# A change to a kernel

A Trainium2 kernel in Tile for eight cores. Each change is traced through the code before it is run; then its result is given, and at the end why.

## The inputs

From the reference program:

~~~python
kernel_name = 'mk_recurrent_d2_jaxref_r8_1ae5a8'
~~~

The reference program's inputs, by name, type and shape, before any split over the cores:

~~~text
L0_attn_x: bfloat16 [4, 1024, 256]
L0_attn_wq: bfloat16 [256, 256]
L0_attn_wk: bfloat16 [256, 256]
L0_attn_wv: bfloat16 [256, 256]
L0_attn_wo: bfloat16 [256, 256]
L0_ffn_w1: bfloat16 [704, 256]
L0_ffn_w2: bfloat16 [704, 256]
L0_ffn_w3: bfloat16 [256, 704]
L1_attn_W_attn: bfloat16 [256, 768]
L1_attn_b_attn: bfloat16 [768]
L1_attn_W_proj: bfloat16 [256, 256]
L1_attn_b_proj: bfloat16 [256]
L1_ffn_w_gate: bfloat16 [256, 1024]
L1_ffn_w_up: bfloat16 [256, 1024]
L1_ffn_w_down: bfloat16 [1024, 256]
~~~

## The kernel

This version passes the check below. Lines that stand in the diff are not repeated here, as marked.

~~~python
import numpy as np
import ml_dtypes
from concourse import bass, mybir
from concourse.libnrt import CoreAddress, logical_to_physical_core_id
from concourse.replica_groups import get_dma_mask_from_physical
AF = mybir.ActivationFunctionType
OP = mybir.AluOpType
AX = mybir.AxisListType
BF = mybir.dt.bfloat16
HF = mybir.dt.float16
F32 = mybir.dt.float32
I32 = mybir.dt.int32
ENG = mybir.EngineType
def input_shard_spec():
    return {}
def _peer(arm, rank):
    logical = arm.logical - arm.logical % 8 + rank
    phys = logical_to_physical_core_id(logical, arm.node_id_4)
    peer = CoreAddress.from_physical(phys)
    return peer.pnc, peer.rid, get_dma_mask_from_physical(arm.pa.phys, phys)
def kernel(tc, ins, outs):
    nc = tc.nc
    out = outs[0]
    with (
        tc.tile_pool(name="cst", bufs=1) as cst,
        tc.tile_pool(name="wk", bufs=2) as wk,
        tc.tile_pool(name="wk1", bufs=1) as wk1,
        tc.tile_pool(name="pp", bufs=4) as pp,
        tc.tile_pool(name="psS", bufs=2, space=bass.MemoryType.PSUM) as psS,
        tc.tile_pool(name="psO", bufs=2, space=bass.MemoryType.PSUM) as psO,
        tc.tile_pool(name="psM", bufs=2, space=bass.MemoryType.PSUM) as psM,
    ):
        K = _Kernel(tc, nc, ins, out, cst, wk, wk1, pp, psS, psO, psM)
        K.run()
class _Kernel:
    def __init__(self, tc, nc, ins, out, cst, wk, wk1, pp, psS, psO, psM):
        self.__dict__.update(locals())
    def T(self, shape, dt, name):
        return self.cst.tile(shape, dt, name=name)
    def misc(self, shape, dt=F32):
        return self.psM.tile(shape, dt, tag="m", name="m")
# ... lines 42 to 60 stand in the diff
        b = nc.sync.snap(pid // 2)
# ... lines 62 to 101 stand in the diff
            nc.vector.memset(t[64:128, 5, :], 0.0)
            src = ins["L0_ffn_" + nme]
            nc.sync.dma_start(out=t[:, 0:5, :], in_=src[0:640, :].rearrange("(o r) i -> r o i", r=128))
            nc.sync.dma_start(out=t[0:64, 5, :], in_=src[640:704, :])
            self.w12.append(t)
        self.w3 = T([128, 2, 704], BF, "r_w3")
        nc.sync.dma_start(out=self.w3[:], in_=ins["L0_ffn_w3"][:, :].rearrange("(o r) i -> r o i", r=128))
# ... lines 109 to 134 stand in the diff
        rs = self.wk.tile([128, n], F32, tag="rs" + tag, name="rs")
        for i, t in enumerate(tiles):
            nc.vector.bn_stats(st[:, i, :], t)
# ... lines 138 to 160 stand in the diff
        ps = self.misc([128, 512])
        nc.tensor.matmul(ps[:, 0:n], lhsT=self.ones32[:], rhs=sums[:], start=True, stop=True)
        g = self.T([128, n], F32, f"gam{n}")
        for i, c in enumerate(counts):
            nc.vector.tensor_scalar(
                out=g[:, i : i + 1], in0=ps[:, i : i + 1], scalar1=1.0 / c[0], scalar2=c[1], op0=OP.mult, op1=c[2]
            )
        th = self.T([128, 2, n], F32, f"th{n}")
        nc.vector.tensor_scalar(out=th[:, 0, :], in0=g[:], scalar1=0.5, scalar2=None, op0=OP.mult)
        nc.vector.tensor_scalar(out=th[:, 1, :], in0=g[:], scalar1=-0.5, scalar2=None, op0=OP.mult)
        return g, th
    def ternary(self, ap, th, i):
        nc, n = self.nc, ap.shape[1]
        a = self.wk1.tile([128, 1536], BF, tag="ta", name="ta")
        b = self.wk1.tile([128, 1536], BF, tag="tb", name="tb")
        nc.vector.tensor_scalar(out=a[:, :n], in0=ap, scalar1=th[:, 0, i : i + 1], scalar2=None, op0=OP.is_gt)
        nc.vector.tensor_scalar(out=b[:, :n], in0=ap, scalar1=th[:, 1, i : i + 1], scalar2=None, op0=OP.is_lt)
        nc.vector.tensor_tensor(out=ap, in0=a[:, :n], in1=b[:, :n], op=OP.subtract)
    def prep_l0_attn(self):
# ... lines 180 to 239 stand in the diff
                f = 3 * h + i
                n = min(128, 704 - 128 * f)
                for o in range(2):
                    nc.tensor.transpose(ps[0:n, i, 128 * o : 128 * o + 128], self.w3[:, o, 128 * f : 128 * f + n], self.ident[:])
            if h == 0:
                nc.vector.tensor_copy(self.w3T[:, 0:3, :], ps[:])
            else:
                nc.vector.tensor_copy(self.w3T[:, 3:5, :], ps[:, 0:2, :])
# ... lines 248 to 451 stand in the diff
                )
            kv = k[:].rearrange("p (a b) n -> p a b n", b=2)
            hi = self.wk1.tile([128, 2, 256], F32, tag="hi", name="hi")
            lo = self.wk1.tile([128, 2, 256], F32, tag="lo", name="lo")
            nc.vector.tensor_tensor(out=hi[:], in0=kv[:, :, 0, :], in1=kv[:, :, 1, :], op=OP.max)
            nc.vector.tensor_tensor(out=lo[:], in0=kv[:, :, 0, :], in1=kv[:, :, 1, :], op=OP.min)
            th = self.wk1.tile([128, 2, 256], F32, tag="thr", name="thr")
# ... lines 459 to 467 stand in the diff
                hf, j = divmod(i, 4)
# ... lines 469 to 517 stand in the diff
        for arm in self.tc.SwitchCoreId(engines=[ENG.Pool], n=128):
            me = arm.logical % 8
            if me != 0:
                pnc, rid, mask = _peer(arm, 0)
                cc.remote_dma(self.recv[ch][:, me, :, :], self.fo[ch][:], remote_sem=sem, pid=pnc, routing_id=rid, dma_engine_mask=mask)
# ... lines 523 to 530 stand in the diff
        ov = self.out[:, :, :].rearrange("b (t k q r) d -> k b q r t d", k=2, q=2, r=64)
        for r in range(8):
            src = self.fo[ch] if r == 0 else self.recv[ch][:, r, :, :]
            for k in range(2):
# ... lines 535 to 594 stand in the diff
~~~

## The check

Each version is built for the chip and then run in the instruction-level simulator with its race detector on. The run must end, and the outputs must be finite and agree with the reference within bounds. A version can fail by a data race, a semaphore race, a deadlock, NaN or inf, wrong values, a read of memory that it has not written, or a refusal by the build. The simulator fills memory that was never written with NaN and refuses most reads of bytes that still belong to an earlier tile. Tile gives a tile its slot at its first write; tiles of one tag take their slots in the order in which the code first writes them, while other ready work may be reordered; a deadlock over slots is found when the kernel is built.

## Change 1, to the kernel above

~~~diff
--- before.py
+++ after.py
@@ -42,19 +42,39 @@
     def run(self):
         nc, tc, T = self.nc, self.tc, self.T
         self.load_inputs()
-        self.oth1 = [T([128, 2, 256], HF, f"oth1_{c}") for c in range(2)]
+        self.XK = [[T([128, 2, 4, 2, 64], HF, f"xk{L}{c}") for c in range(2)] for L in range(2)]
+        self.xs = [T([128, 2, 4, 64], HF, f"xs{c}") for c in range(2)]
+        self.xr = [T([128, 2, 4, 64], HF, f"xr{c}") for c in range(2)]
         self.recv = [T([128, 8, 2, 256], BF, f"recv{c}") for c in range(2)]
+        self.mhalf = T([128, 8], F32, "mhalf")
+        nc.gpsimd.memset(self.mhalf[:], -0.5)
         for c in range(2):
-            nc.gpsimd.memset(self.recv[c][:], 0.0)
+            nc.gpsimd.memset(self.recv[c][:].rearrange("p a b c -> p (a b c)").bitcast(F32), 0.0)
         with tc.collective(
             replica_groups=[list(range(8))],
-            shared_outs=[t[:] for t in (*self.oth1, *self.recv)],
+            shared_outs=[self.xr[c][:] for c in range(2)] + [t[:] for t in self.recv],
             sems=4,
         ) as cc:
             self.cc = cc
             self.body()
+    def const(self, a, dt, name):
+        t = self.T(list(a.shape), dt, name)
+        return t, self.nc.inline_tensor(a, name="c_" + name)
     def load_inputs(self):
         nc, T, ins = self.nc, self.T, self.ins
+        bfd = ml_dtypes.bfloat16
+        self.wa = {}
+        for nme in ("wq", "wk", "wv", "wo"):
+            t = T([128, 2, 256], BF, "r_" + nme)
+            nc.scalar.dma_start(out=t[:], in_=ins["L0_attn_" + nme][:, :].rearrange("(o r) i -> r o i", r=128))
+            self.wa[nme] = t
+        self.ident, d = self.const(np.eye(128, dtype=bfd), BF, "ident")
+        nc.gpsimd.dma_start(out=self.ident[:], in_=d[:, :])
+        self.identh, d = self.const(np.eye(128, dtype=np.float16), HF, "identh")
+        nc.gpsimd.dma_start(out=self.identh[:], in_=d[:, :])
+        hm = (np.arange(128)[:, None] // 16 == np.arange(8)[None, :]).astype(np.float32)
+        self.hmask, d = self.const(hm, F32, "hmask")
+        nc.gpsimd.dma_start(out=self.hmask[:], in_=d[:, :])
         pid = nc.sync.partition_id()
         p = nc.sync.snap(pid % 2)
         q = nc.sync.snap(1 - p)
@@ -62,40 +82,20 @@
         xv = ins["L0_attn_x"][:, :, :].rearrange("b (t k q r) d -> k b q r t d", k=2, q=2, r=64)
         self.xo = T([128, 4, 256], BF, "xo")
         self.xt = T([128, 4, 256], BF, "xt")
-        for k in range(2):
-            nc.sync.dma_start(
-                out=self.xo[64 * k : 64 * k + 64, :, :],
-                in_=xv[k][bass.ds(b, 1), bass.ds(p, 1)].rearrange("b q r t d -> (b q r) t d"),
-            )
-        for k in range(2):
-            nc.sync.dma_start(
-                out=self.xt[64 * k : 64 * k + 64, :, :],
-                in_=xv[k][bass.ds(b, 1), bass.ds(q, 1)].rearrange("b q r t d -> (b q r) t d"),
-            )
-        ident = nc.inline_tensor(np.eye(128, dtype=ml_dtypes.bfloat16), name="c_ident")
+        for dst, who in ((self.xo, p), (self.xt, q)):
+            for k in range(2):
+                nc.sync.dma_start(
+                    out=dst[64 * k : 64 * k + 64, :, :],
+                    in_=xv[k][bass.ds(b, 1), bass.ds(who, 1)].rearrange("b q r t d -> (b q r) t d"),
+                )
         m = np.zeros((2, 128, 64), np.float32)
         tri = np.arange(64)[:, None] <= np.arange(64)[None, :]
         m[:, :64] = tri
         m[1, 64:] = 1.0
-        masks = nc.inline_tensor(m.astype(ml_dtypes.bfloat16), name="c_masks")
-        s = np.zeros((128, 4), np.float32)
-        for c in range(4):
-            s[32 * c + 16, c] = 1.0
-        sel = nc.inline_tensor(s.astype(ml_dtypes.bfloat16), name="c_sel")
-        self.ident = T([128, 128], BF, "ident")
-        self.identh = T([128, 128], HF, "identh")
+        m = ((m - 1.0) * 1e30).astype(bfd)
+        masks = nc.inline_tensor(m, name="c_masks")
         self.mask = T([128, 64], BF, "mask")
-        self.sel = T([128, 4], BF, "sel")
-        nc.scalar.dma_start(out=self.ident[:], in_=ident[:, :])
-        identh = nc.inline_tensor(np.eye(128, dtype=np.float16), name="c_identh")
-        nc.scalar.dma_start(out=self.identh[:], in_=identh[:, :])
-        self.wa = {}
-        for nme in ("wq", "wk", "wv", "wo"):
-            t = T([128, 2, 256], BF, "r_" + nme)
-            nc.scalar.dma_start(out=t[:], in_=ins["L0_attn_" + nme][:, :].rearrange("(o r) i -> r o i", r=128))
-            self.wa[nme] = t
         nc.sync.dma_start(out=self.mask[:], in_=masks[bass.ds(p, 1), :, :].rearrange("o k j -> (o k) j"))
-        nc.sync.dma_start(out=self.sel[:], in_=sel[:, :])
         self.w12 = []
         for nme in ("w1", "w2"):
             t = T([128, 6, 256], BF, "r_" + nme)
@@ -109,26 +109,25 @@
         W = ins["L1_attn_W_attn"]
         self.wattn = T([128, 2, 768], BF, "wattn")
         nc.sync.dma_start(out=self.wattn[:], in_=W[:, :].rearrange("(c r) o -> r c o", r=128))
-        self.bq1 = T([128, 2, 2], BF, "bq1")
-        self.wp = T([128, 4, 256], BF, "wp")
-        nc.vector.memset(self.wp[:], 0.0)
-        wpv = ins["L1_attn_W_proj"][:, :].rearrange("(g c d) o -> c d g o", g=4, c=4)
-        for c in range(4):
-            nc.sync.dma_start(out=self.wp[32 * c : 32 * c + 16, :, :], in_=wpv[c])
         self.wpn = T([128, 2, 256], BF, "wpn")
         nc.sync.dma_start(out=self.wpn[:], in_=ins["L1_attn_W_proj"][:, :].rearrange("(c r) o -> r c o", r=128))
         self.bias = T([128, 6], BF, "bias")
         with nc.allow_non_contiguous_dma(reason="bias column"):
             nc.sync.dma_start(out=self.bias[:], in_=ins["L1_attn_b_attn"][:].rearrange("(c r) -> r c", r=128))
-        self.bp = T([1, 256], BF, "bp")
-        nc.sync.dma_start(out=self.bp[:], in_=ins["L1_attn_b_proj"][:].rearrange("(o r) -> o r", o=1))
+        self.bp = T([128, 256], BF, "bp")
+        nc.sync.dma_start(out=self.bp[:], in_=ins["L1_attn_b_proj"][:].rearrange("(o r) -> o r", o=1).to_broadcast([128, 256]))
         self.wg = T([128, 2, 1024], BF, "wg")
         self.wu = T([128, 2, 1024], BF, "wu")
         nc.sync.dma_start(out=self.wg[:], in_=ins["L1_ffn_w_gate"][:, :].rearrange("(c r) o -> r c o", r=128))
         nc.sync.dma_start(out=self.wu[:], in_=ins["L1_ffn_w_up"][:, :].rearrange("(c r) o -> r c o", r=128))
         self.wd = T([128, 2, 4, 256], BF, "wd")
         nc.sync.dma_start(out=self.wd[:], in_=ins["L1_ffn_w_down"][:, :].rearrange("(f g j) o -> g f j o", f=2, j=4))
-    def layernorm(self, tiles, outs, tag):
+    def copy(self, eng, dst, src):
+        if eng == "s":
+            self.nc.scalar.activation(dst, src, AF.Identity)
+        else:
+            self.nc.vector.tensor_copy(dst, src)
+    def layernorm(self, tiles, outs, tag, act=False):
         nc, n = self.nc, len(tiles)
         st = self.wk.tile([128, n, 6], F32, tag="st" + tag, name="st")
         mv = self.wk.tile([128, n, 2], F32, tag="mv" + tag, name="mv")
@@ -138,23 +137,31 @@
             nc.vector.bn_aggr(mv[:, i, :], st[:, i, :])
         nc.vector.tensor_scalar(out=rs[:], in0=mv[:, :, 1], scalar1=1e-5, scalar2=None, op0=OP.add)
         nc.gpsimd.tensor_tensor(out=rs[:], in0=rs[:], in1=self.mhalf[:, 0:n], op=OP.pow)
+        if act:
+            nb = self.wk.tile([128, n], F32, tag="nb" + tag, name="nb")
+            nc.vector.scalar_tensor_tensor(out=nb[:], in0=mv[:, :, 0], scalar=-1.0, in1=rs[:], op0=OP.mult, op1=OP.mult)
         for i, t in enumerate(tiles):
-            nc.vector.tensor_scalar(
-                out=outs[i], in0=t, scalar1=mv[:, i, 0:1], scalar2=rs[:, i : i + 1], op0=OP.subtract, op1=OP.mult
-            )
-    def transpose_tok(self, src, dst):
-        nc = self.nc
-        ps = self.misc([128, 2, 256], HF)
+            if act and i % 2:
+                nc.scalar.activation(outs[i], t, AF.Identity, bias=nb[:, i : i + 1], scale=rs[:, i : i + 1])
+            else:
+                nc.vector.tensor_scalar(
+                    out=outs[i], in0=t, scalar1=mv[:, i, 0:1], scalar2=rs[:, i : i + 1], op0=OP.subtract, op1=OP.mult
+                )
+    def transpose_tok(self, src, dst, eng):
+        nc = self.nc
+        ps = self.misc([128, 2, 4, 64], HF)
         for i in range(2):
             for c in range(2):
-                nc.tensor.transpose(ps[:, c, 128 * i : 128 * i + 128], src[i][:, 128 * c : 128 * c + 128], self.identh[:])
-        nc.vector.tensor_copy(dst, ps[:])
+                nc.tensor.transpose(
+                    ps[:, c, 2 * i : 2 * i + 2, :].rearrange("p k r -> p (k r)"), src[i][:, 128 * c : 128 * c + 128], self.identh[:]
+                )
+        self.copy(eng, dst, ps[:])
     def absmean(self, tiles, counts):
         nc, n = self.nc, len(tiles)
         sums = self.wk.tile([128, n], F32, tag=f"as{n}", name="as")
         for i, (ap, use_act) in enumerate(tiles):
             if use_act:
-                junk = self.wk1.tile([128, 1536], BF, tag="junk", name="junk")
+                junk = self.wk1.tile([128, 1536], BF, tag="ta", name="junk")
                 nc.scalar.activation(junk[:, : ap.shape[1]], ap, AF.Abs, accum_out=sums[:, i : i + 1])
             else:
                 nc.vector.tensor_reduce(out=sums[:, i : i + 1], in_=ap, axis=AX.X, op=OP.add, apply_absolute_value=True)
@@ -180,60 +187,38 @@
         nc, T = self.nc, self.T
         fl = lambda t: t[:].rearrange("p a b -> p (a b)")
         cnt = (65536.0, 1e-5, OP.max)
-        self.gam_a, th = self.absmean([(fl(self.wa[k]), i % 2 == 1) for i, k in enumerate(("wq", "wk", "wv", "wo"))], [cnt] * 4)
+        names = ("wq", "wk", "wv", "wo")
+        self.gam_a, th = self.absmean([(fl(self.wa[k]), i % 2 == 1) for i, k in enumerate(names)], [cnt] * 4)
         self.gqk = T([128, 1], F32, "gqk")
         nc.vector.tensor_tensor(out=self.gqk[:], in0=self.gam_a[:, 0:1], in1=self.gam_a[:, 1:2], op=OP.mult)
         self.go4 = T([128, 1], F32, "go4")
         nc.vector.tensor_scalar(out=self.go4[:], in0=self.gam_a[:, 3:4], scalar1=0.25, scalar2=None, op0=OP.mult)
-        for i, k in enumerate(("wq", "wk", "wv", "wo")):
+        self.wT = {}
+        for i, k in enumerate(names):
             self.ternary(fl(self.wa[k]), th, i)
-        self.wkT = T([128, 2, 256], BF, "wkT")
-        self.wvT = T([128, 2, 256], BF, "wvT")
-        for k, dst in (("wq", None), ("wk", self.wkT), ("wv", self.wvT)):
+            dst = T([128, 2, 256], BF, k + "T")
             ps = self.misc([128, 2, 256], BF)
             for c in range(2):
                 for o in range(2):
                     nc.tensor.transpose(ps[:, c, 128 * o : 128 * o + 128], self.wa[k][:, o, 128 * c : 128 * c + 128], self.ident[:])
-            if dst is not None:
-                nc.vector.tensor_copy(dst[:], ps[:])
-            else:
-                for c in range(2):
-                    for e in range(2):
-                        nc.vector.tensor_copy(
-                            self.wqe[0][:, c, e, :, e, :],
-                            ps[:, c, :].rearrange("p (a e d) -> p a e d", e=2, d=16)[:, :, e, :],
-                        )
-        wop = T([128, 2, 16, 32], BF, "wop")
-        nc.gpsimd.memset(wop[:], 0.0)
-        nc.gpsimd.tensor_copy(wop[:, :, :, 0:16], self.wa["wo"][:].rearrange("p o (h d) -> p o h d", d=16))
-        self.woT = T([128, 4, 256], BF, "woT")
-        for g2 in range(2):
-            ps = self.misc([128, 2, 256], BF)
-            for i in range(2):
-                g = 2 * g2 + i
-                for o in range(2):
-                    nc.tensor.transpose(
-                        ps[:, i, 128 * o : 128 * o + 128],
-                        wop[:, o, 4 * g : 4 * g + 4, :].rearrange("p h d -> p (h d)"),
-                        self.ident[:],
-                    )
-            nc.vector.tensor_copy(self.woT[:, 2 * g2 : 2 * g2 + 2, :], ps[:])
+            self.copy("s" if i < 3 else "v", dst[:], ps[:])
+            self.wT[k] = dst
     def prep_l0_ffn(self):
         nc, T = self.nc, self.T
         fl = lambda t: t[:].rearrange("p a b -> p (a b)")
         cnt = (704.0 * 256.0, 1e-8, OP.add)
         _, th = self.absmean([(fl(self.w12[0]), True), (fl(self.w12[1]), True), (fl(self.w3), True)], [cnt] * 3)
-        self.ternary(fl(self.w12[0]), th, 0)
-        self.ternary(fl(self.w12[1]), th, 1)
-        self.ternary(fl(self.w3), th, 2)
         self.w12T = [T([128, 2, 768], BF, f"w{k}T") for k in (1, 2)]
         for k in range(2):
+            self.ternary(fl(self.w12[k]), th, k)
             for c in range(2):
                 ps = self.misc([128, 768], BF)
                 for o in range(6):
                     nc.tensor.transpose(ps[:, 128 * o : 128 * o + 128], self.w12[k][:, o, 128 * c : 128 * c + 128], self.ident[:])
                 nc.vector.tensor_copy(self.w12T[k][:, c, :], ps[:])
+        self.ternary(fl(self.w3), th, 2)
         self.w3T = T([128, 6, 256], BF, "w3T")
+        nc.gpsimd.memset(self.w3T[64:128, 5, :], 0.0)
         for h in range(2):
             ps = self.misc([128, 3, 256], BF)
             for i in range(3):
@@ -248,204 +233,194 @@
                 nc.vector.tensor_copy(self.w3T[0:64, 5, :], ps[0:64, 2, :])
     def prep_l1(self):
         nc, T = self.nc, self.T
+        self.b1 = T([128, 6], F32, "b1")
+        nc.gpsimd.tensor_copy(self.b1[:], self.bias[:])
+        bvb = T([128, 2, 128], BF, "bvb")
         for c in range(2):
-            for e in range(2):
-                nc.gpsimd.tensor_copy(
-                    self.wqe[1][:, c, e, :, e, :],
-                    self.wattn[:, c, 0:256].rearrange("p (a e d) -> p a e d", e=2, d=16)[:, :, e, :],
+            nc.gpsimd.tensor_copy(bvb[:, c, :], self.bias[:, 4 + c : 5 + c].to_broadcast([128, 128]))
+        ps = self.misc([128, 256])
+        for c in range(2):
+            nc.tensor.matmul(ps[:], lhsT=bvb[:, c, :], rhs=self.wpn[:, c, :], start=c == 0, stop=c == 1)
+        self.bb4 = T([128, 256], F32, "bb4")
+        nc.vector.tensor_tensor(out=self.bb4[:], in0=ps[:], in1=self.bp[:], op=OP.add)
+        nc.vector.tensor_scalar(out=self.bb4[:], in0=self.bb4[:], scalar1=0.25, scalar2=None, op0=OP.mult)
+    def w_of(self, L, k):
+        if L == 0:
+            return self.wT[("wq", "wk", "wv")[k]][:]
+        return self.wattn[:, :, 256 * k : 256 * k + 256]
+    def proj_q(self, L, ch):
+        nc = self.nc
+        w, x = self.w_of(L, 0), self.XK[L][ch]
+        ps = self.misc([128, 2, 256])
+        for hp in range(2):
+            for c in range(2):
+                nc.tensor.matmul(ps[:, hp, :], lhsT=w[:, c, 128 * hp : 128 * hp + 128], rhs=x[:, c, :, 0, :], start=c == 0, stop=c == 1)
+        qs = self.wk.tile([128, 2, 256], HF, tag="qs", name="qs")
+        if L == 0:
+            nc.vector.tensor_scalar(out=qs[:], in0=ps[:], scalar1=self.gqk[:], scalar2=None, op0=OP.mult)
+        else:
+            for hp in range(2):
+                nc.vector.tensor_scalar(out=qs[:, hp, :], in0=ps[:, hp, :], scalar1=self.b1[:, hp : hp + 1], scalar2=None, op0=OP.add)
+        qp = [self.wk1.tile([128, 8, 256], HF, tag=f"qp{ch}{hp}", name="qp") for hp in range(2)]
+        for hp in range(2):
+            for h in range(8):
+                nc.vector.tensor_scalar(out=qp[hp][:, h, :], in0=qs[:, hp, :], scalar1=self.hmask[:, h : h + 1], scalar2=None, op0=OP.mult)
+        self.QP[L][ch] = qp
+    def proj_k(self, L, ch, eng):
+        nc = self.nc
+        w, x = self.w_of(L, 1), self.XK[L][ch]
+        for hp in range(2):
+            ps = self.misc([128, 512])
+            for c in range(2):
+                nc.tensor.matmul(
+                    ps[:], lhsT=w[:, c, 128 * hp : 128 * hp + 128], rhs=x[:, c, :, :, :].rearrange("p k s r -> p (k s r)"),
+                    start=c == 0, stop=c == 1,
                 )
-        self.b1 = T([128, 6], F32, "b1")
-        nc.vector.tensor_copy(self.b1[:], self.bias[:])
-        self.bqe = T([128, 2, 2], F32, "bqe")
-        for hp in range(2):
-            for e in range(2):
-                nc.vector.tensor_tensor(
-                    out=self.bqe[:, hp, e : e + 1], in0=self.b1[:, hp : hp + 1], in1=self.par[:, e : e + 1], op=OP.mult
-                )
-        ps = self.misc([128, 512])
-        for c in range(2):
-            nc.tensor.matmul(ps[0:1, 0:256], lhsT=self.bias[:, 4 + c : 5 + c], rhs=self.wpn[:, c, :], start=c == 0, stop=c == 1)
-        bb = T([1, 256], BF, "bb")
-        nc.vector.tensor_tensor(out=bb[:], in0=ps[0:1, 0:256], in1=self.bp[:], op=OP.add)
-        nc.sync.dma_start(out=self.wp[16:17, 0, :], in_=bb[:])
-    def proj_q(self, L, xo, ch):
-        nc = self.nc
-        for hp in range(2):
-            ps = self.misc([128, 2, 256])
-            for e in range(2):
-                for c in range(2):
-                    w = self.wqe[L][:, c, e, 4 * hp : 4 * hp + 4, :, :].rearrange("p a e d -> p (a e d)")
-                    nc.tensor.matmul(ps[:, e, :], lhsT=w, rhs=xo[:, c, :], start=c == 0, stop=c == 1)
-            dst = self.QT[L][:, hp, :, 256 * ch : 256 * ch + 256]
+            dst = self.KT[L][:, hp, 512 * ch : 512 * ch + 512]
             if L == 0:
-                nc.vector.tensor_scalar(out=dst, in0=ps[:], scalar1=self.gqk[:], scalar2=None, op0=OP.mult)
+                self.copy(eng, dst, ps[:])
+            elif eng == "s":
+                nc.scalar.activation(dst, ps[:], AF.Identity, bias=self.b1[:, 2 + hp : 3 + hp])
             else:
-                for e in range(2):
-                    nc.vector.tensor_scalar(out=dst[:, e, :], in0=ps[:, e, :], scalar1=self.bqe[:, hp, e : e + 1], scalar2=None, op0=OP.add)
-    def proj_k(self, L, xo, xt, ch):
-        nc = self.nc
-        for hp in range(2):
-            ps = self.misc([128, 2, 256])
-            for s, x in enumerate((xo, xt)):
-                for c in range(2):
-                    if L == 0:
-                        w = self.wkT[:, c, 128 * hp : 128 * hp + 128]
-                    else:
-                        w = self.wattn[:, c, 256 + 128 * hp : 384 + 128 * hp]
-                    nc.tensor.matmul(ps[:, s, :], lhsT=w, rhs=x[:, c, :], start=c == 0, stop=c == 1)
-            src = ps[:].rearrange("p s (k r) -> p k s r", r=64)
-            dst = self.KT[L][:, hp, 4 * ch : 4 * ch + 4, :, :]
-            if L == 0:
-                nc.vector.tensor_copy(dst, src)
-            else:
-                nc.vector.tensor_scalar(out=dst, in0=src, scalar1=self.b1[:, 2 + hp : 3 + hp], scalar2=None, op0=OP.add)
-    def proj_v(self, L, xo, xt, ch):
-        nc = self.nc
+                nc.vector.tensor_scalar(out=dst, in0=ps[:], scalar1=self.b1[:, 2 + hp : 3 + hp], scalar2=None, op0=OP.add)
+    def proj_v(self, L, ch, eng):
+        nc = self.nc
+        w, x = self.w_of(L, 2), self.XK[L][ch]
         for k2 in range(2):
             ps = self.misc([128, 2, 256])
             for i in range(2):
                 k = 2 * k2 + i
-                for s, x in enumerate((xo, xt)):
-                    for c in range(2):
-                        w = self.wvT[:, c, :] if L == 0 else self.wattn[:, c, 512:768]
-                        nc.tensor.matmul(
-                            ps[64 * s : 64 * s + 64, i, :], lhsT=x[:, c, 64 * k : 64 * k + 64], rhs=w, start=c == 0, stop=c == 1
-                        )
+                for c in range(2):
+                    nc.tensor.matmul(
+                        ps[:, i, :], lhsT=x[:, c, k, :, :].rearrange("p s r -> p (s r)"), rhs=w[:, c, :], start=c == 0, stop=c == 1
+                    )
             kb = 4 * ch + 2 * k2
             dst = self.VA[L][:, kb : kb + 2, :, 0:16]
             src = ps[:].rearrange("p i (h d) -> p i h d", d=16)
             if L == 0:
-                nc.vector.tensor_scalar(out=dst, in0=src, scalar1=self.gam_a[:, 2:3], scalar2=None, op0=OP.mult)
+                if eng == "s":
+                    nc.scalar.activation(dst, src, AF.Identity, scale=self.gam_a[:, 2:3])
+                else:
+                    nc.vector.tensor_scalar(out=dst, in0=src, scalar1=self.gam_a[:, 2:3], scalar2=None, op0=OP.mult)
             else:
-                nc.vector.tensor_copy(dst, src)
-    def attention(self, L, ch):
+                self.copy(eng, dst, src)
+    def attention(self, L, ch, hp):
         nc = self.nc
         if ch == 0:
-            units = [[(0, 0, 256, True)], [(1, 64, 192, True)], [(2, 128, 128, True), (3, 192, 64, True)]]
+            units = [[(0, 0, 256, 0)]]
         else:
-            units = [[(k, 0, 256, k == 4)] for k in range(5)]
-            units += [[(5, 64, 192, True)], [(6, 128, 128, True), (7, 192, 64, True)]]
-        last = units[-1][-1][0]
-        obs = []
-        for g in range(4):
-            hp, s2 = divmod(g, 2)
-            o = self.psO.tile([128, 256], F32, tag="o", name="o")
+            units = [[(k, 0, 256, 0)] for k in range(5)]
+        b = 4 * ch
+        units += [[(b + 1, 64, 192, 64)], [(b + 2, 128, 128, 128), (b + 3, 192, 64, 64)]]
+        last = [4 * ch + 1, 4 * ch + 3]
+        o = self.psO.tile([128, 2, 8, 17], F32, tag="o", name="o")
+        first = True
+        for g in range(2):
             for u in units:
-                s = self.psS.tile([128, 2, 512], F32, tag="s", name="s")
-                pt = self.pp.tile([128, 2, 512], BF, tag="p", name="p")
-                w = sum(x[2] for x in u)
-                off = 0
-                for kb, q0, n, _ in u:
-                    for e in range(2):
-                        for r in range(2):
-                            a = 32 * (2 * s2 + r)
+                s = self.psS.tile([128, 4, 256], F32, tag="s", name="s")
+                c0 = u[-1][3]
+                if c0:
+                    pt = self.PD[self.pd_i % len(self.PD)]
+                    self.pd_i += 1
+                else:
+                    pt = self.pp.tile([128, 4, 256], BF, tag="p", name="p")
+                for kb, q0, n, col in u:
+                    diag = kb >= 4 * ch
+                    for h in range(4):
+                        nc.tensor.matmul(
+                            s[:, h, col : col + n],
+                            lhsT=self.KT[L][:, hp, 128 * kb : 128 * kb + 128],
+                            rhs=self.QP[L][ch][hp][:, 4 * g + h, q0 : q0 + n],
+                            start=h % 2 == 0 and kb == u[0][0],
+                            stop=h % 2 == 1 and not diag,
+                        )
+                    if diag:
+                        for h2 in range(2):
                             nc.tensor.matmul(
-                                s[:, r, 2 * off + e * n : 2 * off + e * n + n],
-                                lhsT=self.KT[L][a : a + 32, hp, kb, :, :].rearrange("p s r -> p (s r)"),
-                                rhs=self.QT[L][a : a + 32, hp, e, 256 * ch + q0 : 256 * ch + q0 + n],
-                                start=True,
-                                stop=True,
+                                s[:, 2 * h2 : 2 * h2 + 2, col : col + 64],
+                                lhsT=self.ident[:],
+                                rhs=self.mask[:].unsqueeze(1).to_broadcast([128, 2, 64]),
+                                start=False,
+                                stop=kb == u[-1][0],
                             )
-                    off += n
-                nc.scalar.activation(pt[:, :, 0 : 2 * w], s[:, :, 0 : 2 * w], AF.Exp, scale=0.25)
-                off = 0
-                for kb, q0, n, diag in u:
-                    pv = pt[:, :, 2 * off : 2 * off + 2 * n].rearrange("p r (e n) -> p r e n", e=2)
-                    if diag:
-                        for r in range(2):
-                            blk = pv[:, r, :, 0:64]
-                            nc.gpsimd.tensor_tensor(
-                                out=blk, in0=blk, in1=self.mask[:].unsqueeze(1).to_broadcast([128, 2, 64]), op=OP.mult
+                nc.scalar.activation(pt[:, :, c0:256], s[:, :, c0:256], AF.Exp, scale=0.25)
+                for kb, q0, n, col in u:
+                    for tt in range(2):
+                        if q0 >= 128 * (tt + 1):
+                            continue
+                        a = col - q0 + 128 * tt if n >= 128 else 0
+                        for h in range(4):
+                            nc.tensor.matmul(
+                                o[:, tt, 4 * g + h, :],
+                                lhsT=pt[:, h, a : a + 128],
+                                rhs=self.VA[L][:, kb, 8 * hp + 4 * g + h, 0:17],
+                                start=first,
+                                stop=kb == last[1] and g == 1 and h == 3,
                             )
-                    for c in range(4):
-                        nc.tensor.matmul(
-                            o[32 * c : 32 * c + 32, q0 : q0 + n],
-                            lhsT=self.VA[L][:, kb, 4 * g + c, :],
-                            rhs=pv[:, c // 2, c % 2, :],
-                            start=kb == 0,
-                            stop=kb == last,
-                        )
-                    off += n
-            ob = self.wk.tile([128, 256], BF, tag=f"ob{g}", name="ob")
-            nc.vector.tensor_copy(ob[:], o[:])
-            obs.append(ob)
-        return obs
-    def finish(self, obs, wo, emit):
-        nc = self.nc
-        sm = self.misc([128, 2, 16])
-        for g in range(4):
-            for tt in range(2):
-                nc.tensor.matmul(
-                    sm[:, tt, 4 * g : 4 * g + 4], lhsT=obs[g][:, 128 * tt : 128 * tt + 128], rhs=self.sel[:], start=True, stop=True
-                )
-        rec = self.wk.tile([128, 2, 16], F32, tag="rec", name="rec")
-        nc.vector.reciprocal(rec[:], sm[:])
-        rb = self.wk1.tile([128, 2, 16, 32], BF, tag="rb", name="rb")
-        nc.vector.tensor_copy(rb[:], rec[:].unsqueeze(3).to_broadcast([128, 2, 16, 32]))
-        ons = []
-        for g in range(4):
-            r = self.misc([128, 256])
-            for tt in range(2):
-                nc.tensor.matmul(
-                    r[:, 128 * tt : 128 * tt + 128],
-                    lhsT=rb[:, tt, 4 * g : 4 * g + 4, :].rearrange("p h d -> p (h d)"),
-                    rhs=self.ident[:],
-                    start=True,
-                    stop=True,
-                )
-            on = self.wk.tile([128, 256], BF, tag=f"on{g}", name="on")
-            nc.vector.tensor_tensor(out=on[:], in0=obs[g][:], in1=r[:], op=OP.mult)
-            ons.append(on)
+                            first = False
+        idx = (2 * L + ch) * 2 + hp
+        nc.vector.tensor_copy(self.SM[:, idx, :, :], o[:, :, :, 16])
+        rec = self.wk.tile([128, 2, 8], F32, tag="rec", name="rec")
+        nc.vector.reciprocal(rec[:], self.SM[:, idx, :, :])
+        on = self.wk.tile([128, 2, 8, 16], BF, tag="on", name="on")
+        nc.vector.tensor_tensor(
+            out=on[:], in0=o[:, :, :, 0:16], in1=rec[:].unsqueeze(3).to_broadcast([128, 2, 8, 16]), op=OP.mult
+        )
+        ps = self.misc([128, 2, 128], BF)
         for tt in range(2):
-            y = self.misc([128, 256])
-            for g in range(4):
-                nc.tensor.matmul(y[:], lhsT=ons[g][:, 128 * tt : 128 * tt + 128], rhs=wo[:, g, :], start=g == 0, stop=g == 3)
-            emit(tt, y)
+            nc.tensor.transpose(ps[:, tt, :], on[:, tt, :, :].rearrange("p h d -> p (h d)"), self.ident[:])
+        ot = self.wk.tile([128, 2, 128], BF, tag=f"ot{hp}", name="ot")
+        nc.vector.tensor_copy(ot[:], ps[:])
+        return ot
+    def project(self, ots, w, emit):
+        nc = self.nc
+        y = self.misc([128, 2, 256])
+        for tt in range(2):
+            for c in range(2):
+                nc.tensor.matmul(y[:, tt, :], lhsT=ots[c][:, tt, :], rhs=w[:, c, :], start=c == 0, stop=c == 1)
+            emit(tt, y[:, tt, :])
     def gate(self, dst, ps):
         nc = self.nc
         t = self.wk.tile([128, 256], F32, tag="gt", name="gt")
         nc.scalar.activation(t[:], ps, AF.Tanh, scale=0.25)
         nc.vector.scalar_tensor_tensor(out=dst, in0=t[:], scalar=1.0, in1=ps, op0=OP.add, op1=OP.mult)
-    def ffn0(self, xo, ch):
-        nc = self.nc
+    def ffn0(self, ch):
+        nc = self.nc
+        x = self.XK[0][ch]
         h = self.wk.tile([128, 6, 256], BF, tag="h0", name="h0")
         for f in range(6):
-            n = min(128, 704 - 128 * f)
             ps = self.misc([128, 2, 256])
             for k in range(2):
                 for c in range(2):
                     nc.tensor.matmul(
-                        ps[0:n, k, :], lhsT=self.w12T[k][:, c, 128 * f : 128 * f + n], rhs=xo[:, c, :], start=c == 0, stop=c == 1
+                        ps[:, k, :], lhsT=self.w12T[k][:, c, 128 * f : 128 * f + 128], rhs=x[:, c, :, 0, :], start=c == 0, stop=c == 1
                     )
             t = self.wk.tile([128, 256], F32, tag="t0", name="t0")
-            nc.scalar.activation(t[0:n, :], ps[0:n, 0, :], AF.Tanh, scale=0.5)
-            nc.vector.scalar_tensor_tensor(out=h[0:n, f, :], in0=t[0:n, :], scalar=1.0, in1=ps[0:n, 1, :], op0=OP.add, op1=OP.mult)
+            nc.scalar.activation(t[:], ps[:, 0, :], AF.Tanh, scale=0.5)
+            nc.vector.scalar_tensor_tensor(out=h[:, f, :], in0=t[:], scalar=1.0, in1=ps[:, 1, :], op0=OP.add, op1=OP.mult)
         for tt in range(2):
             ps = self.misc([128, 256])
             for f in range(6):
-                n = min(128, 704 - 128 * f)
-                nc.tensor.matmul(
-                    ps[:], lhsT=h[0:n, f, 128 * tt : 128 * tt + 128], rhs=self.w3T[0:n, f, :], start=f == 0, stop=f == 5
-                )
+                nc.tensor.matmul(ps[:], lhsT=h[:, f, 128 * tt : 128 * tt + 128], rhs=self.w3T[:, f, :], start=f == 0, stop=f == 5)
             self.gate(self.gu[0][:, 2 * ch + tt, :], ps[:])
-    def ffn1(self, xo, ch):
-        nc = self.nc
+    def ffn1(self, ch):
+        nc = self.nc
+        x = self.XK[1][ch]
         hs = self.wk.tile([128, 2, 4, 256], BF, tag="hs", name="hs")
         for hf in range(2):
             h = self.wk.tile([128, 4, 256], F32, tag="h1", name="h1")
+            k = self.wk1.tile([128, 4, 256], F32, tag="k1", name="k1")
             for j in range(4):
                 ps = self.misc([128, 2, 256])
-                for k, w in enumerate((self.wg, self.wu)):
+                for kk, w in enumerate((self.wg, self.wu)):
                     for c in range(2):
                         wv = w[:, c, 512 * hf : 512 * hf + 512].rearrange("p (g j) -> p j g", j=4)[:, j, :]
-                        nc.tensor.matmul(ps[:, k, :], lhsT=wv, rhs=xo[:, c, :], start=c == 0, stop=c == 1)
+                        nc.tensor.matmul(ps[:, kk, :], lhsT=wv, rhs=x[:, c, :, 0, :], start=c == 0, stop=c == 1)
                 t = self.wk.tile([128, 256], F32, tag="t1", name="t1")
                 nc.scalar.activation(t[:], ps[:, 0, :], AF.Tanh, scale=0.5)
                 a = self.wk.tile([128, 256], F32, tag="a1", name="a1")
                 nc.vector.scalar_tensor_tensor(out=a[:], in0=t[:], scalar=1.0, in1=ps[:, 0, :], op0=OP.add, op1=OP.mult)
                 nc.vector.tensor_tensor(out=h[:, j, :], in0=a[:], in1=ps[:, 1, :], op=OP.mult)
-            k = self.wk1.tile([128, 4, 256], F32, tag="k1", name="k1")
-            for j in range(4):
                 nc.vector.tensor_scalar(
                     out=k[:, j, :].bitcast(I32), in0=h[:, j, :].bitcast(I32), scalar1=0x7FFFFFFC, scalar2=3 - j,
                     op0=OP.bitwise_and, op1=OP.bitwise_or,
@@ -459,9 +434,9 @@
             nc.vector.tensor_tensor(out=th[:, 0, :], in0=hi[:, 0, :], in1=hi[:, 1, :], op=OP.min)
             nc.vector.tensor_tensor(out=th[:, 1, :], in0=lo[:, 0, :], in1=lo[:, 1, :], op=OP.max)
             nc.vector.tensor_tensor(out=th[:, 0, :], in0=th[:, 0, :], in1=th[:, 1, :], op=OP.max)
-            m = self.wk1.tile([128, 4, 256], BF, tag="m1", name="m1")
-            nc.vector.tensor_tensor(out=m[:], in0=k[:], in1=th[:, 0:1, :].to_broadcast([128, 4, 256]), op=OP.is_ge)
-            nc.vector.tensor_tensor(out=hs[:, hf, :, :], in0=h[:], in1=m[:], op=OP.mult)
+            nc.vector.tensor_tensor(out=k[:], in0=k[:], in1=th[:, 0:1, :].to_broadcast([128, 4, 256]), op=OP.is_ge)
+            for j in range(4):
+                nc.gpsimd.tensor_tensor(out=hs[:, hf, j, :], in0=h[:, j, :], in1=k[:, j, :], op=OP.mult)
         for tt in range(2):
             ps = self.misc([128, 256])
             for i in range(8):
@@ -469,49 +444,36 @@
                 nc.tensor.matmul(
                     ps[:], lhsT=hs[:, hf, j, 128 * tt : 128 * tt + 128], rhs=self.wd[:, hf, j, :], start=i == 0, stop=i == 7
                 )
-            self.gate(self.gu[1][:, 2 * ch + tt, :], ps[:])
+            t = 2 * ch + tt
+            self.gate(self.gu[1][:, t, :], ps[:])
+            b = self.wk.tile([128, 256], F32, tag="bg", name="bg")
+            nc.gpsimd.tensor_tensor(out=b[:], in0=self.gu[1][:, t, :], in1=self.bb4[:], op=OP.mult)
+            nc.gpsimd.tensor_tensor(out=self.x1[:, t, :], in0=self.x1[:, t, :], in1=b[:], op=OP.add)
     def consts(self):
         nc, T = self.nc, self.T
-        self.mhalf = T([128, 8], F32, "mhalf")
-        nc.gpsimd.memset(self.mhalf[:], -0.5)
         self.ones32 = T([128, 128], F32, "ones32")
         nc.gpsimd.memset(self.ones32[:], 1.0)
-        self.wqe, self.QT, self.KT, self.VA, self.gu = [], [], [], [], []
+        self.QP, self.KT, self.VA, self.gu = [[None] * 2, [None] * 2], [], [], []
         for L in range(2):
-            w = T([128, 2, 2, 8, 2, 16], BF, f"wqe{L}")
-            nc.gpsimd.memset(w[:], 0.0)
-            self.wqe.append(w)
-            self.QT.append(T([128, 2, 2, 512], HF, f"QT{L}"))
-            self.KT.append(T([128, 2, 8, 2, 64], HF, f"KT{L}"))
-            v = T([128, 8, 16, 32], BF, f"VA{L}")
-            nc.gpsimd.memset(v[:, :, :, 16:32], 0.0)
+            self.KT.append(T([128, 2, 1024], HF, f"KT{L}"))
+            v = T([128, 8, 16, 18], BF, f"VA{L}")
             nc.gpsimd.memset(v[:, :, :, 16:17], 1.0)
             self.VA.append(v)
             self.gu.append(T([128, 4, 256], F32, f"gu{L}"))
-        par = np.zeros((128, 2), np.float32)
-        par[:, 0] = (np.arange(128) // 16) % 2 == 0
-        par[:, 1] = 1 - par[:, 0]
-        pd = nc.inline_tensor(par, name="c_par")
-        self.par = T([128, 2], F32, "par")
-        nc.sync.dma_start(out=self.par[:], in_=pd[:, :])
+        self.PD = [T([128, 4, 256], BF, f"pd{i}") for i in range(4)]
+        for t in self.PD:
+            nc.gpsimd.memset(t[:, :, 0:64], 0.0)
+        self.pd_i = 0
+        self.SM = T([128, 8, 2, 8], F32, "SM")
         self.x1 = T([128, 4, 256], F32, "x1")
-        self.xn1 = [T([128, 2, 256], HF, f"xn1_{c}") for c in range(2)]
-        self.xnT = [[T([128, 2, 256], HF, f"xnT{s}{c}") for c in range(2)] for s in range(2)]
         self.fo = [T([128, 2, 256], BF, f"fo{c}") for c in range(2)]
-    def send(self, dst, src, sem, rank_of):
-        for arm in self.tc.SwitchCoreId(engines=[ENG.Pool], n=128):
-            me = arm.logical % 8
-            to = rank_of(me)
-            if to is not None:
-                pnc, rid, mask = _peer(arm, to)
-                self.cc.remote_dma(dst(me), src, remote_sem=sem, pid=pnc, routing_id=rid, dma_engine_mask=mask)
     def exchange(self, ch):
         cc = self.cc
         sem = cc.sems[ch]
         for arm in self.tc.SwitchCoreId(engines=[ENG.Pool], n=128):
             pnc, rid, mask = _peer(arm, (arm.logical % 8) ^ 1)
-            cc.remote_dma(self.oth1[ch][:], self.xn1[ch][:], remote_sem=sem, pid=pnc, routing_id=rid, dma_engine_mask=mask)
-            cc.wait_inc(sem, bin(mask).count("1"), acquire=[self.oth1[ch][:]])
+            cc.remote_dma(self.xr[ch][:], self.xs[ch][:], remote_sem=sem, pid=pnc, routing_id=rid, dma_engine_mask=mask)
+            cc.wait_inc(sem, bin(mask).count("1"), acquire=[self.xr[ch][:]])
     def collect(self, ch):
         nc, cc = self.nc, self.cc
         sem = cc.sems[2 + ch]
@@ -523,8 +485,6 @@
             else:
                 cnt = 0
                 for r in range(1, 8):
-                    pnc, rid, _ = _peer(arm, r)
-                    src = [k for k in range(128) if k // 8 == int(arm) // 8]
                     phys = logical_to_physical_core_id(arm.logical - arm.logical % 8 + r, arm.node_id_4)
                     cnt += bin(get_dma_mask_from_physical(phys, arm.pa.phys)).count("1")
                 cc.wait_inc(sem, cnt, acquire=[self.recv[ch][:]])
@@ -535,60 +495,62 @@
                 eng = nc.sync if k == 0 else nc.scalar
                 eng.dma_start(out=ov[k, r // 2, r % 2, :, 2 * ch : 2 * ch + 2, :], in_=src[64 * k : 64 * k + 64, :, :])
     def body(self):
-        nc = self.nc
         self.consts()
         xb = [[self.T([128, 256], HF, f"xb{s}{i}") for i in range(4)] for s in range(2)]
-        self.layernorm(
-            [self.xo[:, i, :] for i in range(4)] + [self.xt[:, i, :] for i in range(4)],
-            [xb[0][i][:] for i in range(4)] + [xb[1][i][:] for i in range(4)],
-            "0",
-        )
-        self.prep_l0_attn()
-        for ch in range(2):
+        for c in range(2):
+            self.layernorm(
+                [x[:, 2 * c + i, :] for x in (self.xo, self.xt) for i in range(2)],
+                [xb[s][2 * c + i][:] for s in range(2) for i in range(2)],
+                f"0{c}", act=True,
+            )
+            if c == 0:
+                self.prep_l0_attn()
             for s in range(2):
-                self.transpose_tok([xb[s][2 * ch][:], xb[s][2 * ch + 1][:]], self.xnT[s][ch][:])
-        for ch in range(2):
-            self.proj_k(0, self.xnT[0][ch], self.xnT[1][ch], ch)
-            self.proj_q(0, self.xnT[0][ch], ch)
-            self.proj_v(0, self.xnT[0][ch], self.xnT[1][ch], ch)
-        obs = self.attention(0, 0)
+                self.transpose_tok([xb[s][2 * c][:], xb[s][2 * c + 1][:]], self.XK[0][c][:, :, :, s, :], "v" if s else "s")
+            self.proj_k(0, c, "s" if c == 0 else "v")
+            self.proj_q(0, c)
+            self.proj_v(0, c, "s" if c == 0 else "v")
+        a = [self.attention(0, 0, hp) for hp in range(2)]
         self.prep_l0_ffn()
         self.prep_l1()
-        for ch in range(2):
-            self.ffn0(self.xnT[0][ch], ch)
-        obs2 = self.attention(0, 1)
-        self.l0_end(obs, 0)
+        self.ffn0(0)
+        b = [self.attention(0, 1, 0)]
+        self.l0_end(a, 0)
         self.l1_start(0)
-        self.l0_end(obs2, 1)
-        obs = self.attention(1, 0)
-        self.ffn1(self.xn1[0], 0)
+        self.ffn0(1)
+        b += [self.attention(0, 1, 1)]
+        self.l0_end(b, 1)
+        a = [self.attention(1, 0, hp) for hp in range(2)]
         self.l1_start(1)
-        obs2 = self.attention(1, 1)
-        self.ffn1(self.xn1[1], 1)
-        self.l1_end(obs, 0)
-        self.l1_end(obs2, 1)
-    def l0_end(self, obs, ch):
+        self.ffn1(0)
+        self.l1_end(a, 0)
+        b = [self.attention(1, 1, hp) for hp in range(2)]
+        self.ffn1(1)
+        self.l1_end(b, 1)
+    def l0_end(self, ots, ch):
         nc = self.nc
         def emit(tt, y):
             t = 2 * ch + tt
             m = self.wk.tile([128, 256], F32, tag="ym", name="ym")
-            nc.vector.scalar_tensor_tensor(out=m[:], in0=y[:], scalar=self.go4[:], in1=self.gu[0][:, t, :], op0=OP.mult, op1=OP.mult)
+            nc.vector.scalar_tensor_tensor(out=m[:], in0=y, scalar=self.go4[:], in1=self.gu[0][:, t, :], op0=OP.mult, op1=OP.mult)
             nc.vector.tensor_tensor(out=self.x1[:, t, :], in0=m[:], in1=self.xo[:, t, :], op=OP.add)
-        self.finish(obs, self.woT, emit)
+        self.project(ots, self.wT["wo"], emit)
         xb = [self.wk.tile([128, 256], HF, tag=f"xb1{i}", name="xb1") for i in range(2)]
         self.layernorm([self.x1[:, 2 * ch + i, :] for i in range(2)], [x[:] for x in xb], "1")
-        self.transpose_tok([x[:] for x in xb], self.xn1[ch][:])
+        self.transpose_tok([x[:] for x in xb], self.xs[ch][:], "v")
         self.exchange(ch)
+        nc.vector.tensor_copy(self.XK[1][ch][:, :, :, 0, :], self.xs[ch][:])
+        nc.vector.tensor_copy(self.XK[1][ch][:, :, :, 1, :], self.xr[ch][:])
     def l1_start(self, ch):
-        self.proj_q(1, self.xn1[ch], ch)
-        self.proj_k(1, self.xn1[ch], self.oth1[ch], ch)
-        self.proj_v(1, self.xn1[ch], self.oth1[ch], ch)
-    def l1_end(self, obs, ch):
+        self.proj_q(1, ch)
+        self.proj_k(1, ch, "v")
+        self.proj_v(1, ch, "v")
+    def l1_end(self, ots, ch):
         nc = self.nc
         def emit(tt, y):
             t = 2 * ch + tt
             m = self.wk.tile([128, 256], F32, tag="ym", name="ym")
-            nc.vector.scalar_tensor_tensor(out=m[:], in0=y[:], scalar=0.25, in1=self.gu[1][:, t, :], op0=OP.mult, op1=OP.mult)
+            nc.vector.scalar_tensor_tensor(out=m[:], in0=y, scalar=0.25, in1=self.gu[1][:, t, :], op0=OP.mult, op1=OP.mult)
             nc.vector.tensor_tensor(out=self.fo[ch][:, tt, :], in0=m[:], in1=self.x1[:, t, :], op=OP.add)
-        self.finish(obs, self.wp, emit)
+        self.project(ots, self.wpn, emit)
         self.collect(ch)
~~~

### Trace

1. The diff, in order.
 - `run`: new `XK`, `xs`, `xr`; `mhalf` moved here; `recv` memset as F32; `shared_outs` becomes `xr` and `recv`.
 - `load_inputs`: `hmask` added, the mask becomes additive, `bp` is broadcast; `wp`, `sel` go (`par`, `wqe` go from `consts`).
 - `layernorm` gains an ACT path; `transpose_tok` goes through `copy`; `junk` takes tag `ta`.
 - Weight prep: four transposed weights, zeroed `w3T` tail, `bb4`.
 - Projections: `QP` per head, new `KT`/`VA` layouts.
 - `attention`: new PSUM tiles `s`, `o`; fixed `PD` tiles; `finish` becomes `project`.
 - `ffn0`/`ffn1`: full 128 rows, `k` mask in place, bias folded into `x1`.
 - `body` reordered.

2. Space, in bytes per partition.
 - `cst`: exchange, receive and `mhalf` buffers 28704; loaded inputs, weights and constants through `wd` bring 63456; `ones32`, `KT`, `VA`, `gu`, `PD`, `SM`, `x1`, `xb`, `fo` bring 108512; gammas 108704; `wT` 112800; `w12T` 118944; `w3T` 122016; `b1`, `bvb`, `bb4` 123584.
 - `wk1`: `qp` 16384, `ta`/`tb` 6144, `k1` 4096, `hi`/`lo`/`thr` 6144, giving 156352.
 - `pp`: 4 × 2048, giving 164544.
 - `wk`: about 21632 per buffer, twice 43264, giving about 207808.
 - The Trainium skill (SBUF) puts usable space at 224 − 16, about 208 KiB, so about 5 KiB remains.
 - PSUM: `s` is 4096 B, two banks × 2 bufs = 4; `o` is 272 × 4 = 1088 B, one bank × 2; `m` one bank × 2. Eight banks exactly.

3. Score start flags. `start=h % 2 == 0 and kb == u[0][0]`. In `s`, heads 0,1 fill bank 0 and heads 2,3 bank 1. For unit (0,0,256,0), h=0 starts and clears bank 0's bits; h=1 finds them clear and overwrites; h=2 starts bank 1. The mask matmul then adds to columns 0:64 of both heads. Does the paired unit (2,128,128,128),(3,192,64,64) lose data? kb=2 writes 128:256 and masks 128:192; kb=3, without start, writes 64:128 on clear bits, then masks 64:128. No start falls between. The Trainium skill (PSUM) says a matmul without `first_mm` overwrites clear elements and adds to set ones, and the columns are disjoint.

4. The `o` accumulator. `start=first` is true only for the first matmul, g=0, h=0, tt=0. All sixteen 17-column groups lie in one bank; each first visit overwrites and later visits add. For ch=0: kb 0 reaches both tt, kb 1 both, kb 2 and 3 only tt=1. The final stop is kb=4ch+3, g=1, h=3. Matmuls start and complete in program order by the Trainium skill (TensorE), so the clear lands first.

5. Do the probability slices hold written bytes?
 - (1,64,192,64): exp writes 64:256; tt=0 reads a=0, 0:128; tt=1 reads 128:256.
 - kb 2: `q0 >= 128` skips tt=0; tt=1 reads 128:256.
 - kb 3: n=64, a=0, so 0:128 = zeros for queries 128–191 and columns 64:128 for 192–255.
 - Columns 0:64 come from `memset(t[:, :, 0:64], 0.0)`, and exp never touches them because c0=64. Reuse of `PD` after four diagonal units is an ordinary tile dependency.

6. Mask arithmetic. `(m - 1.0) * 1e30` gives 0 or −1e30, finite in bf16. The identity product gives −1e30 or 0, and exp(−2.5e29) is 0. Could an inf or NaN form? Zero times −1e30 stays zero, so none does.

7. Heads and key order. `hmask` is partition//16 == h. `QP[...][hp][:, 4*g+h]` keeps 16 rows, so the 128-row contraction equals one head's product; `VA` uses head `8*hp+4*g+h`, the same one. `KT` columns are 512·ch + 128k + 64s + r, read at 128·kb with kb=4ch+k. `proj_v` puts (s r) on partitions in the same order, and the mask has own rows 0–63 and other rows 64–127. Consistent. `VA` columns 0:16 come from `proj_v`, 16 from the memset; column 17 is never read.

8. Projection operands. `rhs=x[:, c, :, 0, :]` is [128,4,64] into `ps[:, hp, :]` of [128,256]. Free counts match at 256, and the pattern is partition plus two dimensions. `wT` has input channels on partitions for wq, wk, wv and wo alike; `on` transposed gives partition h·16+d, which pairs with chunk c=hp in `wpn` and `wT["wo"]`.

9. Bias. `bvb` columns all equal the value bias, so every row of `ps` is bv·W. `bb4` = 0.25(bv·W + bp). Formerly the ones row added bb to y before 0.25·y·gu; now `x1` gains gu·bb4. `ffn1(ch)` precedes `l1_end(·, ch)`, and `layernorm` of `x1` precedes both in code order. Equal value, once each.

10. FFN rows. Rows 704–767 of w1/w2 come from `memset(t[64:128, 5, :], 0.0)`; ternary of 0 stays 0, so h there is (0+1)·0 = 0. `w3T[64:128, 5, :]` is memset by Pool; rows 0–63 are copied. In `ffn1`, `k` is written per j, compared in place after `th` is complete, then multiplied on Pool from SBUF only.

11. Slots. `ta` carries `junk` and then ternary's `a`, in code order and released before the next. `qp00` for layer 1 is first written after `attention(0,0,·)`. `ot0` order: (0,0), (0,1), (1,0), (1,1); the third needs the first, whose last reader is `l0_end(a,0)`, earlier. `misc` is never held across three tiles. Is there a cycle? None appears.

12. Exchange. `remote_dma(self.xr[ch][:], self.xs[ch][:]...)`, then `wait_inc` with `acquire=[self.xr[ch][:]]`, then the copy of `xr` into `XK[1]`. `xr[ch]` is written once per channel and has no local writer. Every core sends before it waits. In `collect`, only unused names went; non-zero ranks send and only rank 0 waits. `sems[0..3]` stay separate.

13. Smaller operands. `nb` = −mean·rs is written before ACT reads it; `mhalf` is set before `body`. The F32 bitcast covers 4096 bf16 = 2048 words. `project` fills one bank twice: the second start clears bits only, after y[:,0] is complete, and same-bank PE/DVE access is serialized by the tile tracker. Nothing left references `wqe`, `sel`, `par` or `xn1`.

14. Weighing. The riskiest new access is the 0:64 part of `PD` beside shared-bank accumulation in `s` and `o`; the one-time zero memset and the single start per bank close it. The residual doubts are the 5 KiB space margin and the builder's view of the stepped rhs. No fault was found, so the forecast is that the version passes.

Verdict before the run: it passes the check (chance of passing: 77 in 100).

### Result

The version passed the check.

## Why change 1 passed

A near version failed with a data race:

~~~text
concourse.bass_interp.WorkerRaceCondition: Worker process crashed during simulation: 1 (exit code 1)
Worker 1 raised bass_rust.RaceCondition: Multi-core race on recv0_171: prior op issued by core 0, current op issued by core 3 (detected on core 0)
WRITE(recv0_171) without proper synchronization with prior op WRITE(recv0_171) which is core 0 Pool instruction #16, but this WRITE is only synchronized with core 0 Pool instructions through #4.
Prior Instruction I-200 :  PL Memset wait:S[DMAHOSTGEN0_88]>=16 out=[dt.bfloat16@recv0_171_set:[[4096, 128], [1, 4096]]] mode=Const constant=0  layer=timed_kernel
[cut]
~~~

From that version to this one:

~~~diff
--- before.py
+++ after.py
@@ -47,4 +47,8 @@
         self.xr = [T([128, 2, 4, 64], HF, f"xr{c}") for c in range(2)]
         self.recv = [T([128, 8, 2, 256], BF, f"recv{c}") for c in range(2)]
+        self.mhalf = T([128, 8], F32, "mhalf")
+        nc.gpsimd.memset(self.mhalf[:], -0.5)
+        for c in range(2):
+            nc.gpsimd.memset(self.recv[c][:].rearrange("p a b c -> p (a b c)").bitcast(F32), 0.0)
         with tc.collective(
             replica_groups=[list(range(8))],
@@ -448,6 +452,4 @@
     def consts(self):
         nc, T = self.nc, self.T
-        self.mhalf = T([128, 8], F32, "mhalf")
-        nc.gpsimd.memset(self.mhalf[:], -0.5)
         self.ones32 = T([128, 128], F32, "ones32")
         nc.gpsimd.memset(self.ones32[:], 1.0)
@@ -466,6 +468,4 @@
         self.x1 = T([128, 4, 256], F32, "x1")
         self.fo = [T([128, 2, 256], BF, f"fo{c}") for c in range(2)]
-        for c in range(2):
-            nc.gpsimd.memset(self.recv[c][:], 0.0)
     def exchange(self, ch):
         cc = self.cc
~~~

The near version broke at the zero fill of `recv`, because the peers write into the same buffer: in `collect`, ranks other than 0 issue `cc.remote_dma(self.recv[ch][:, me, :, :], self.fo[ch][:], ...)` into rank 0.

Here `nc.gpsimd.memset(self.recv[c][:].rearrange("p a b c -> p (a b c)").bitcast(F32), 0.0)` stands in `run`, before `with tc.collective(`. In the near version `nc.gpsimd.memset(self.recv[c][:], 0.0)` stood in `consts`, which `body` calls inside the collective.

The message ties to that move. The prior op is core 0's Pool memset, instruction #16. Core 3's write is ordered only after core 0's Pool instructions through #4. The message does not print that write, but the `remote_dma` in `collect`, here for channel 0, is the only write by a peer into `recv` in the printed code. `wait_inc` with `acquire=[self.recv[ch][:]]` cannot help, since it orders only rank 0's own later accesses, not a peer's write against an earlier local memset.

The rule, inferred from the message and the passing placement, is that a peer's write into a buffer in `shared_outs` is ordered behind local work on that buffer done before the collective is entered, not behind work inside it unless something later, such as a send that is ordered after that work and that the peer waits for, carries that order to the peer. In `exchange` rank 0 sends only to rank 1 (`(arm.logical % 8) ^ 1`), so no message that rank 0 sends after the fill reaches core 3.

The fill was already before the collective in the starting kernel. `xr` has no local writer, so it needs no such protection.

The trace in hindsight. The forecast was right, but the trace never asked what orders the `recv` fill before the peers' writes. Step 12 closes only the reader's side, with `acquire`, and asks about a local writer for `xr` only; step 13 counts the words of the bitcast fill (4096 bf16 = 2048 words, correct) and not its position. Step 14 rests on the zero columns of `PD`, a sound check but not the point the near version shows.



The pass settles the space doubt of step 2 (about 212,800 − 207808, so about 5,000 bytes left) and the builder's view of the stepped `rhs`. It settles nothing about the chip.

To carry over. When a buffer listed in `shared_outs` is also filled locally, check that the fill stands before `with tc.collective(`; `acquire=` on the receiver orders only its own later accesses, not a peer's write against that fill.
